# A change to a kernel

A Trainium2 kernel in raw Bass. Each change is traced through the code before it is run; then its result is given, and at the end why.

## The inputs

From the reference program:

~~~python
kernel_name = 'mk_gps_d1_gnn_r8_c18a45'
~~~

The reference program's inputs, by name, type and shape:

~~~text
x: float32 [6250, 256]
src: int32 [100000]
dst: int32 [100000]
L0_gnn_W1l: float32 [256, 256]
L0_gnn_b1: float32 [256]
L0_gnn_W1r: float32 [256, 256]
L0_gnn_W2l: float32 [256, 256]
L0_gnn_b2: float32 [256]
L0_gnn_W2r: float32 [256, 256]
L0_mix_Wqkv: float32 [768, 256]
L0_mix_ln1_g: float32 [256]
L0_mix_ln1_b: float32 [256]
L0_mix_W1: float32 [256, 256]
L0_mix_b1: float32 [256]
L0_mix_W2: float32 [256, 256]
L0_mix_b2: float32 [256]
L0_mix_ln2_g: float32 [256]
L0_mix_ln2_b: float32 [256]
L0_ffn_W1: float32 [256, 1024]
L0_ffn_b1: float32 [1024]
L0_ffn_Wg: float32 [1024, 8]
L0_ffn_bg: float32 [8]
L0_ffn_Wd: float32 [8, 1024, 256]
L0_ffn_bd: float32 [8, 256]
~~~

## The kernel

This version passes the check below. Parts that the changes do not touch are left out, as marked.

~~~python
from contextlib import ExitStack
import concourse.bass as bass
import concourse.mybir as mybir
F32, F16, BF16, I32 = mybir.dt.float32, mybir.dt.float16, mybir.dt.bfloat16, mybir.dt.int32
ALU, ACT, AX = mybir.AluOpType, mybir.ActivationFunctionType, mybir.AxisListType
P = 128
N, C, EDGES = 6250, 256, 100000
CH = C // P
TILES = -(-N // P)
LAST_ROWS = N - (TILES - 1) * P
SC = 4
SUPER = EDGES // (SC * P) + 2
# ... lines 13 to 16 left out
HID, NE = 1024, 8
HJ = HID // P
SLOTS = (N + NE * (P - 1)) // P
EPS_LN, EPS_ATTN = 1e-5, 1e-6
# ... lines 21 to 29 stand in the diff
assert TILES % GROUP == 0
HALVES = [(0, 4), (4, GROUP)]
STORED = [(0, 2), (2, 4), (4, GROUP)]
class Line:
    def __init__(self, sem, names, credit=False):
        self.sem, self.names = sem, list(names)
        self.at = 0
        self.n = len(self.names)
        self.credit = self.n * credit
        assert len(set(self.names)) == self.n
    def done(self, ins, name):
        assert self.names[self.at % self.n] == name, (self.names[self.at % self.n], name)
        self.at += 1
        ins.then_inc(self.sem, 1)
    def skip(self, eng, name):
        assert self.names[self.at % self.n] == name
        self.at += 1
        eng.sem_inc(self.sem, 1)
    def wait(self, eng, name, i, back=0):
        eng.wait_ge(self.sem, i * self.n + (self.credit + self.names.index(name) + 1 - back * self.n))
def turns(eng, n):
    yield True, 0
    with eng.Fori(1, n) as i:
        yield False, i
def chain_names(p):
    return [p + x for x in ("v", "y0", "a1", "b1", "y1", "a2", "b2", "c2", "y2")]
def ln_names(p):
    return [p + "st", p + "ag"] + chain_names(p)
def build(nc, x, srcL, dstL, dst_tail, w, out):
    with ExitStack() as ctx:
        def sb(name, shape, dt=F32):
            return ctx.enter_context(nc.sbuf_tensor(name, shape, dt))
        def sem(name):
            return ctx.enter_context(nc.semaphore(name))
        def dram(name, shape, dt=F32):
            return nc.dram_tensor(name, shape, dt, kind="Internal").ap()
        xh_d = dram("xh_d", [TILES * P, 2 * C], F16)
        hh_d = dram("hh_d", [TILES * P, 2 * C], F16)
# ... lines 68 to 74 stand in the diff
        S = sb("S", [P, NS, SC, P], F16)
        edges = sb("edges", [P, 2, SUPER * SC])
        dsti, dst = edges[:, 0, :].bitcast(I32), edges[:, 1, :]
        ix = sb("ix", [P, RING, SC], I32)
# ... lines 79 to 82 left out
        ident = sb("ident", [P, P])
# ... lines 84 to 91 left out
        mT = sb("mT", [P, CH, P])
# ... lines 93 to 95 left out
        HL = sb("HL", [P, 2 * C], F16)
        w1 = sb("w1", [P, 2, CH, C])
# ... lines 98 to 112 stand in the diff
            a = big[:, used[0]:used[0] + n]
            used[0] += n
# ... lines 115 to 126 left out
        wd = big[:, 0:HJ * NE * C].rearrange("p (j e c) -> p j e c", j=HJ, e=NE)
        abuf = sb("abuf", [P, 6, C])
        mbuf = sb("mbuf", [P, 2080])
        parts = {"xTm": C, "xnS": C, "qS": C, "hTm": C, "m_x1": C, "m_o": C, "KVs": CH * (P + 4), "v1": CH * (P + 1), "zd": HEADS}
        at = 0
        for name, n in parts.items():
            parts[name] = mbuf[:, at:at + n]
            at += n
# ... lines 135 to 143 stand in the diff
        xhl = G.rearrange("p a b c -> p (a b) c")[:, 0:GROUP, :]
        xb = Gf[:, GROUP * C:2 * GROUP * C].rearrange("p (t c) -> p t c", c=C)
# ... lines 146 to 164 left out
        ete = sb("ete", [1, SLOTS, NE - 1])[:]
        etf, et = sb("etf", [1, SLOTS]), sb("et", [1, SLOTS], I32)
        prob = sb("prob", [P, TILES])
        OL = Gf[:, 0:GROUP * P].rearrange("p (t r) -> p t r", r=P)
# ... lines 169 to 177 stand in the diff
        FR = B7
        d_x = [sem(f"d_x{g}") for g in range(GROUP)]
        d_edges, d_w, d_ck, s_x, s_gb2, d_fbd = (sem(n) for n in ("d_edges", "d_w", "d_ck", "s_x", "s_gb2", "d_fbd"))
# ... lines 181 to 186 stand in the diff
        v_setup = Line(sem("v_setup"), [f"s{i}" for i in range(200)])
        s_tab, s_const, s_ck, s_lmax, s_onehot, s_var = (sem(n) for n in ("s_tab", "s_const", "s_ck", "s_lmax", "s_onehot", "s_var"))
        passed = {n: sem("passed_" + n) for n in ("SP", "Pool", "DVE", "Activation")}
        def hold(e, name):
            e.sem_inc(passed[name], 1)
# ... lines 192 to 196 left out
        AXN = Line(sem("a_xnT"), ["xnT"], credit=1)
        PN = Line(sem("pe_norm"), ["tr"], credit=1)
        VI = Line(sem("v_item"), ["S"])
        PI = Line(sem("pe_item"), ["sum"], credit=NS)
        v_zero = sem("v_zero")
        VM1 = Line(sem("v_mean1"), ["cnt", "rc", "lo", "mean"])
        AM1 = Line(sem("a_meanT1"), ["mT"])
        VB1 = Line(sem("v_hidden1"), ["hi", "hlo"], credit=2)
        AH1 = Line(sem("a_hiddenT1"), ["hT"], credit=2)
        VR1 = Line(sem("v_res1"), ["res"], credit=4)
        AX1 = Line(sem("a_xT1"), ["xT"])
        AR1 = Line(sem("a_relu1"), ["relu"], credit=2)
        PT1 = Line(sem("pe_tr1"), ["tr1"])
# ... lines 210 to 212 left out
        AM2 = Line(sem("a_meanT2"), ["mT"])
        VX2 = Line(sem("v_x2"), ["x2"] + ln_names("G") + ["xf"])
        VL2 = Line(sem("v_lg2"), ["lg"], credit=4)
# ... lines 216 to 225 stand in the diff
        PMA = Line(sem("pe_mixa"), ["kv", "q"], credit=1)
        PAC = Line(sem("pe_acc"), ["acc"], credit=1)
        v_kv = Line(sem("v_kv"), [f"s{i}" for i in range(20)])
        PMt = Line(sem("pe_att"), ["t"])
        PMB = Line(sem("pe_mlp"), ["tr", "w1", "w2"], credit=1)
        AS2 = Line(sem("a_s2"), ["s2"], credit=2)
        AMB = Line(sem("a_mlp"), ["x1T0", "x1T1", "gl0", "gl1"])
        VD = Line(sem("v_ln"), ["st2", "ag2", "den", "rc", "tz", "s", "st1", "ag1"] + chain_names("")
                  + ["n1", "n2", "res"], credit=2)
        v_rt = Line(sem("v_rt"), [f"s{i}" for i in range(200)])
# ... lines 236 to 249 stand in the diff
            def step(ins, name):
                line.done(ins, p + name)
                line.wait(eng, p + name, i)
            step(eng.tensor_scalar(v, var, EPS_LN, None, ALU.add), "v")
# ... lines 254 to 261 left out
        def layer_norm(eng, line, i, p, x_in):
            line.done(eng.bn_stats(lnt[:, 16:22], x_in), p + "st")
            line.wait(eng, p + "st", i)
            hold(eng, "DVE")
            line.done(eng.bn_aggr(lnt[:, 0:2], lnt[:, 16:22]), p + "ag")
            line.wait(eng, p + "ag", i)
            rstds(eng, line, i, p)
# ... lines 269 to 281 left out
        def part(e, t, back, do):
            if isinstance(t, int):
                if 0 <= t - back < TILES:
                    do(t - back)
            elif back == 0:
                do(t)
            else:
                with e.If(t > back - 1):
                    do(within(e, (t - back) & 63, TILES - 1 - back))
        def matmuls(eng, out_ap, pairs):
            for n, (a, b) in enumerate(pairs):
                ins = eng.matmul(out_ap, a, b, start=(n == 0), stop=(n == len(pairs) - 1))
            return ins
# ... lines 295 to 301 stand in the diff
                if g == 1:
                    e.dma_start(dsti, dstL).then_inc(d_edges, 16)
# ... lines 304 to 309 left out
                else:
                    e.dma_start(res[:, lo_t:hi_t - 1, 0:C],
                                x[lo_t * P:(hi_t - 1) * P, :].rearrange("(t p) c -> p t c", p=P)).then_inc(d_x[g], 16)
                    e.dma_start(res[0:LAST_ROWS, hi_t - 1, 0:C], x[(hi_t - 1) * P:N, :]).then_inc(d_x[g], 16)
# ... lines 314 to 319 left out
            e.dma_start(tv[:], ck_d.partition_broadcast(P)).then_inc(d_ck, 16)
            def half(a):
                return a.rearrange("(h p) o -> p h o", p=P)
            loads = [(w1l, half(w["w1lT"])), (w1r, half(w["w1rT"])), (w2l, half(w["w2lT"])), (w2r, half(w["w2rT"])),
                     *((bias_f[:, n * C:n * C + C], w[b].partition_broadcast(3)) for n, b in enumerate(("gb1", "gb2", "mb2"))),
                     (wq, half(w["wqkvT"])[:, :, 0:C]), (wkv, half(w["wqkvT"])[:, :, C:3 * C]),
                     (mw1, half(w["mw1T"])), (mw2, half(w["mw2T"])),
                     (lnT[:, 0:CH], w["ln1_gL"]), (lnT[:, CH:2 * CH], w["ln1_bL"]),
# ... lines 328 to 334 stand in the diff
                for n, (a, b) in enumerate(STORED):
                    VL.wait(e, "lo", g * GROUP + (b - 1))
                    hold(e, "SP")
                    at = bass.ds(g * (GROUP * P) + a * P, (b - a) * P)
                    e.dma_start(xh_d[at, :].rearrange("(t p) c -> p t c", p=P), xhl[:, a:b, :]).then_inc(d_xst[n], 16)
                    e.dma_start(xn_d[at, :].rearrange("(t p) c -> p t c", p=P), xb[:, a:b, :]).then_inc(d_xst[n], 16)
            def indices(c, r):
                e.dma_start(ix[:, r, :], srcL[:, bass.ds(c * SC, SC)]).then_inc(d_ix[r], 16)
# ... lines 343 to 363 left out
            EVERY = SUPER // RING // NE
            with e.Fori(0, NE) as k:
                with e.Fori(0, EVERY) as b:
# ... lines 367 to 379 stand in the diff
            e.iota(ii[:, 0:P], pattern=[[1, P]], base=0, channel_multiplier=0).then_inc(p_const, 1)
# ... lines 381 to 384 left out
            for layer in range(2):
                table = (xh_d, hh_d)[layer]
                if layer == 0:
                    for u in range(len(STORED)):
                        e.wait_ge(d_xst[u], OPENED + 32 * (TILES // GROUP))
                    PN.wait(e, "tr", TILES - 1)
                    e.wait_ge(d_edges, 32)
                    e.wait_ge(s_tab, 1)
                else:
                    e.wait_ge(d_h, 3 * OPENED + 16 * TILES)
                def gather(c, r, turn, tile=None):
                    if tile is not None:
                        e.wait_ge(PI.sem, c + tile + (PI.credit + 1 - RING + layer * ITEMS))
                        hold(e, "Pool")
                    e.wait_ge(d_ix[r], turn * 16 + (-(-(SUPER - r) // RING) * layer + 1) * 16)
# ... lines 400 to 407 left out
                with e.Fori(1, SUPER // RING) as b:
                    w = e.value_load(free_words[0:1, bass.ds(b - 1, 1)], min_val=0, max_val=(1 << 24) - 1)
                    for r in range(RING):
                        gather(b * RING + r, r, b, within(e, (w >> (6 * r)) & 63, TILES - 1))
                w = e.value_load(free_words[0:1, SUPER // RING - 1:SUPER // RING], min_val=0, max_val=(1 << 24) - 1)
# ... lines 413 to 453 stand in the diff
            def step(ins):
                v_setup.done(ins, f"s{n_setup[0]}")
# ... lines 456 to 462 stand in the diff
            step(e.tensor_copy(iof[:, 0:P + 3], ii[:]))
            step(e.tensor_scalar(ident[:], iof[:, 0:P], iof[:, P + 2:P + 3], None, ALU.is_equal))
# ... lines 465 to 489 left out
            with e.Fori(0, TILES // GROUP) as g:
                e.wait_ge(s_x, g + 1)
                hold(e, "DVE")
                for u in range(GROUP):
                    e.bn_stats(st6[:, bass.ds(g * GROUP + u, 1), :].rearrange("p a c -> p (a c)"),
                               res[:, bass.ds(g * GROUP + u, 1), 0:C].rearrange("p a c -> p (a c)")).then_inc(v_st, 1)
# ... lines 496 to 523 left out
            with e.Fori(0, TILES // GROUP) as g:
                for u in range(GROUP):
                    i = g * GROUP + u
                    stored = [n for n, (a, b) in enumerate(STORED) if a <= u < b][0]
                    e.wait_ge(d_xst[stored], g * 32 + OPENED)
                    e.wait_ge(PN.sem, g * GROUP + PN.credit)
# ... lines 530 to 535 left out
            def split(line_step, parts, left, t):
                for n in range(2):
                    line_step(e.tensor_copy(t, left))
                    line_step(e.scalar_tensor_tensor(left, t, minus[:, n:n + 1], left, ALU.mult, ALU.add))
# ... lines 540 to 546 stand in the diff
                for u, (k, t, c, last) in enumerate(items):
                    g = k + layer * ITEMS
                    e.wait_ge(PI.sem, g + (PI.credit + 1 - nu))
# ... lines 550 to 553 left out
            def tile_mean(line, t):
                rc = RC[:, bass.ds(t, 1)]
                line.done(e.tensor_scalar(lo[:], AGG[:, C:2 * C], rc, None, ALU.mult), "lo")
                line.wait(e, "lo", t)
# ... lines 558 to 560 left out
            def finish1(t, g, mix_done):
# ... lines 562 to 568 left out
                def hidden(t):
                    AR1.wait(e, "relu", t)
                    e.wait_ge(d_h, t * 16 + 3 * OPENED)
                    VB1.done(e.tensor_copy(HL[:, 0:C], hb[:]), "hi")
                    VB1.wait(e, "hi", t)
                    VB1.done(e.tensor_tensor(HL[:, C:2 * C], hb[:], HL[:, 0:C], ALU.subtract), "hlo")
# ... lines 575 to 577 left out
                    VR1.done(e.tensor_tensor(res_tile(t), res_tile(t), FR[:, 0:C], ALU.add), "res")
# ... lines 579 to 581 left out
            for first, i in turns(e, TILES):
                items = body_items(e, i, 0, ITEMS_A, 0)
                one_hots(items, 0)
                if not first:
                    PAC.wait(e, "acc", i, 1)
# ... lines 587 to 602 left out
            for h in range(CH):
                acc = B6[:, h * (P + 1):(h + 1) * (P + 1)]
# ... lines 605 to 669 left out
                step("res", mo(lambda: e.scalar_tensor_tensor(res_tile(i - 2), m_t[:], lnt[:, 7:8], res_tile(i - 2),
                                                              ALU.mult, ALU.add)))
# ... lines 672 to 700 left out
                    VX2.done(e.tensor_scalar(m_t[:], res_tile(t), lnt[:, 0:1], lnt[:, 6:7], ALU.subtract, ALU.mult), "xf")
                def logits(t):
                    PL2.wait(e, "lg", t)
                    VL2.done(e.tensor_copy(LG[:, bass.ds(t, 1), :].rearrange("p a e -> p (a e)"), B6[:, 0:NE]), "lg")
# ... lines 705 to 797 left out
            nodes, probs, there = (FT[:, k * SLOTS:(k + 1) * SLOTS] for k in range(3))
            rt(e.tensor_copy(node_g[:], nodes))
            rt(e.tensor_scalar(place[:], there, -float(NO_ROW), float(NO_ROW), ALU.mult, ALU.add))
            rt(e.tensor_tensor(place[:], place[:], nodes, ALU.add))
# ... lines 802 to 830 stand in the diff
            e.wait_ge(s_var, 1)
            e.activation(sd[:], mv[:, :, 1], ACT.Sqrt, bias=epsb[:, 0:1]).then_inc(a_setup, 1)
            def transposed(i, u):
                PN.wait(e, "tr", i)
# ... lines 835 to 848 left out
            def finish1(t):
                def relu(t):
                    PH1.wait(e, "h", t)
                    VB1.wait(e, "hlo", t, 1)
                    AR1.done(e.activation(hb[:], FO[:, 0:C], ACT.Relu), "relu")
                def store(t):
                    VB1.wait(e, "hlo", t)
                    e.dma_start(hh_d[bass.ds(t * P, P), :], HL[:]).then_inc(d_h, 16)
                def meanT(t):
                    PT1.wait(e, "tr1", t)
                    AM1.done(e.activation(mT[:], FT[:, 0:C].rearrange("p (h t) -> p h t", h=CH), ACT.Copy), "mT")
                def hiddenT(t):
                    PB1.wait(e, "tr2", t)
                    AH1.done(e.activation(hT[:], FH.rearrange("p (h t) -> p h t", h=CH), ACT.Copy), "hT")
# ... lines 863 to 865 left out
                part(e, t, 0, lambda t: xT_copy(AX1, xTs[:], t))
                part(e, t, 2, store)
            def finishes(items):
                for k, t, c, last in items:
# ... lines 870 to 875 stand in the diff
                VMA.wait(e, "k", i, 1)
                AMA.done(e.activation(ek, B4[:, 0:C], ACT.Exp), "ek")
                AMA.done(e.activation(rk, B4[:, 0:C], ACT.Relu), "rk")
                PAC.wait(e, "acc", i, 1)
                AMA.done(e.activation(v1[:, :, 0:P], B4[:, C:2 * C].rearrange("p (h t) -> p h t", h=CH), ACT.Copy), "v")
                PMA.wait(e, "q", i)
# ... lines 882 to 884 left out
                VMA.wait(e, "q", i, 1)
# ... lines 886 to 888 left out
                VMA.wait(e, "q", i)
                e.dma_start(qT_d[bass.ds(i * P, P), :], qb).then_inc(d_q, 16)
            e.wait_ge(d_q, OPENED + 16 * TILES)
            for u in range(len(STORED)):
                e.wait_ge(d_xst[u], OPENED + 32 * (TILES // GROUP))
            def load_b(i):
                e.dma_start(xnS, xn_d[bass.ds(i * P, P), :]).then_inc(d_lx, 16)
                e.dma_start(qS, qT_d[bass.ds(i * P, P), :].rearrange("p (h t) -> p h t", h=CH)).then_inc(d_lq, 16)
            load_b(0)
            def next_loads(i):
                VD.wait(e, "s", i)
                PMt.wait(e, "t", i)
                load_b(i + 1)
            def turn_b(i, stage):
                if stage >= 2:
                    PMB.wait(e, "w2", i - 2)
                    VD.wait(e, "n2", i, 1)
                    AS2.done(e.activation(m_o, B6[:, 0:C], ACT.Copy), "s2")
                if stage >= 1 and stage <= 3:
                    PMB.wait(e, "tr", i - 1)
                    for h in range(CH):
                        AMB.done(e.activation(x1T[:, h, :], B5[:, h * P:(h + 1) * P], ACT.Identity, scale=lnT[:, h:h + 1],
                                              bias=lnT[:, CH + h:CH + h + 1]), f"x1T{h}")
                items = body_items(e, i, 1, ITEMS_B, TILES * ITEMS_A) if stage <= 2 else []
                finishes(items[0:1])
                if stage >= 1 and stage <= 3:
                    PMB.wait(e, "w1", i - 1)
# ... lines 916 to 931 left out
            PMB.wait(e, "w2", TILES - 1)
# ... lines 933 to 958 stand in the diff
                for k, t, c, last in body_items(e, i, 2, ITEMS_2, 0):
                    with e.If(last == 1):
                        finish2(t)
            for t in range(TILES, TILES + 2):
# ... lines 963 to 973 stand in the diff
            with e.Fori(0, TILES // GROUP) as g:
                for u in range(GROUP):
                    i = g * GROUP + u
                    VN.wait(e, "xn", i)
                    e.wait_ge(AXN.sem, g * GROUP + (u - 1 if u else 0) + AXN.credit)
                    for h in range(CH):
                        ins = e.transpose(pb[4 + u % 2][:, h * P:(h + 1) * P], xb[:, u, h * P:(h + 1) * P], ident[:])
# ... lines 981 to 983 left out
            AXN.wait(e, "xnT", TILES - 1)
            e.wait_ge(s_gb2, 1)
# ... lines 986 to 991 left out
            def add_item(item, u, layer):
# ... lines 993 to 996 left out
                for j in range(SC):
# ... lines 998 to 1000 left out
                    ins = e.matmul(AGG[:], S[:, u, j, :], G[:, bass.ds(slot, 1), j, :].rearrange("p a c -> p (a c)"),
                                   start=False, stop=False, skip_group_check=True)
                PI.done(ins, "sum")
            def transposes(bank, off, a):
                for h in range(CH):
                    ins = e.transpose(bank[:, off + h * P:off + (h + 1) * P], a[:, h * P:(h + 1) * P], ident[:])
                return ins
            def finish1(t):
                def tr2(t):
                    AR1.wait(e, "relu", t)
                    AH1.wait(e, "hT", t, 1)
                    PB1.done(transposes(FT, C, hb), "tr2")
                def out1(t):
# ... lines 1014 to 1019 left out
                    for h in range(CH):
                        ins = e.matmul(FO[:, 0:C], mT[:, h, :], w1l[:, h, :], start=False, stop=(h == CH - 1))
# ... lines 1022 to 1027 left out
                def tr1(t):
# ... lines 1029 to 1041 left out
            def accumulate(i):
                VMA.wait(e, "k", i)
                AMA.wait(e, "v", i)
                for h in range(CH):
                    ins = e.matmul(B6[:, h * (P + 1):(h + 1) * (P + 1)], kb[:, h * P:(h + 1) * P], v1[:, h, :],
                                   start=False, stop=False, skip_group_check=True)
                PAC.done(ins, "acc")
            for first, i in turns(e, TILES):
# ... lines 1050 to 1055 left out
                for d in range(CH):
                    ins = matmuls(e, B5[:, d * P:(d + 1) * P], [(wq[:, h, d * P:(d + 1) * P], xTm[:, h, :]) for h in range(CH)])
# ... lines 1058 to 1061 left out
            def turn_b(i, stage):
                mlp, items = stage in (1, 2, 3), None
                if stage <= 2:
                    e.wait_ge(d_lq, i * 16 + 16)
                    VD.wait(e, "tz", i, 1)
                    for h in range(CH):
                        ins = e.matmul(B4[:, h * (P + 4):(h + 1) * (P + 4)], qS[:, h, :], KVs[:, h, :], start=True, stop=True)
                    PMt.done(ins, "t")
                if mlp:
                    VD.wait(e, "n1", i - 1)
# ... lines 1072 to 1074 left out
                if mlp:
                    AMB.wait(e, "x1T1", i - 1)
                    for d in range(CH):
                        ins = matmuls(e, B5[:, d * P:(d + 1) * P], [(mw1[:, h, d * P:(d + 1) * P], x1T[:, h, :]) for h in range(CH)])
# ... lines 1079 to 1081 left out
                if mlp:
                    AMB.wait(e, "gl1", i - 1)
                    AS2.wait(e, "s2", i - 2) if stage > 1 else None
                    out2 = [(hTm[:, h, :], mw2[:, h, :], B6[:, 0:C]) for h in range(CH)] + [(ones3[:], mb2, B6[:, 0:C])]
                    out2 += [(x1T[:, h, :], ident[:], B6[:, h * P:(h + 1) * P]) for h in range(CH)]
                    for n, (a, b, o) in enumerate(out2):
                        ins = e.matmul(o, a, b, start=(n == 0), stop=(n == len(out2) - 1), skip_group_check=True)
# ... lines 1089 to 1091 left out
            with e.Fori(2, TILES) as i:
                turn_b(i, 2)
            for t in range(TILES, TILES + 3):
# ... lines 1095 to 1116 stand in the diff
                    VM2.wait(e, "mean", t)
# ... lines 1118 to 1126 stand in the diff
            for t in range(TILES, TILES + 3):
                finish2(t)
# ... lines 1129 to 1131 left out
            e.matmul(B5[:, 0:TILES * NE], ones16[:], e16, start=True, stop=True).then_inc(pe_rt, 1)
            clear(FT[:, 0:3 * SLOTS])
            with e.Fori(0, TILES // GROUP) as g:
                for h, (a, b) in enumerate(HALVES):
                    VP.wait(e, f"prob{h}", g)
                    for u in range(a, b):
                        ins = e.matmul(FT[:, 0:3 * SLOTS], OL[:, u, :], RH[:, u, :, :].rearrange("p k s -> p (k s)"),
                                       start=False, stop=False, skip_group_check=True)
                    PP.done(ins, f"sum{h}")
# ... lines 1141 to 1164 stand in the diff
    from concourse.bass_utils import run_bass_kernel_spmd
    a = {k: np.asarray(v) for k, v in inputs.items()}
# ... lines 1167 to 1169 left out
    laid = {
        "x": a["x"],
        "srcL": src.reshape(SUPER * SC, P).T, "dstL": dst.reshape(SUPER * SC, P).T,
        "dst_tail": dst[SC * P - 1::SC * P],
        "w1lT": a["L0_gnn_W1l"].T, "w1rT": a["L0_gnn_W1r"].T, "w2lT": a["L0_gnn_W2l"].T, "w2rT": a["L0_gnn_W2r"].T,
        "gb1": a["L0_gnn_b1"], "gb2": a["L0_gnn_b2"],
# ... lines 1176 to 1182 stand in the diff
    arrays, ap = {}, {}
    for name, v in laid.items():
# ... lines 1185 to 1191 left out
~~~

## The check

Each version is built for the chip and then run in the instruction-level simulator with its race detector on. The run must end, and the outputs must be finite and agree with the reference within bounds. A version can fail by a data race, a semaphore race, a deadlock, NaN or inf, wrong values, a read of memory that it has not written, or a refusal by the build. The simulator fills memory that was never written with NaN and refuses most reads of bytes that still belong to an earlier tile.

## Change 1, to the kernel above

~~~diff
--- before.py
+++ after.py
@@ -21,9 +21,11 @@
 ITEMS_A, ITEMS_B, ITEMS_2 = 2, 3, 5
 NS = ITEMS_2
 NO_ROW = 1 << 20
-SPLIT_AT = 8
-RB_SLOTS = 4
-assert SLOTS % RB_SLOTS == 0
+SPLIT_AT = 3
+RB_SLOTS = 8
+OB_SLOTS = 4
+HROW = HID + C
+assert SLOTS % RB_SLOTS == 0 and RB_SLOTS % OB_SLOTS == 0
 OPENED = 16
 assert ITEMS == TILES * (ITEMS_A + ITEMS_B) == TILES * ITEMS_2
 GROUP = 7
@@ -68,7 +70,7 @@
         xn_d = dram("xn_d", [(TILES + 1) * P, C])
         qT_d = dram("qT_d", [(TILES + 1) * P, C])
         ck_d = dram("ck_d", [2 * P])
-        x2_d = dram("x2_d", [TILES * P, C])
+        hx_d = dram("hx_d", [TILES * P, HROW])
         res = sb("res", [P, TILES, C])
         big = sb("big", [P, 16640])
         G = sb("G", [P, RING, SC, 2 * C], F16)
@@ -98,15 +100,15 @@
         w1l, w1r = w1[:, 0], w1[:, 1]
         w2l, w2r = (sb(f"w{n}", [P, CH, C]) for n in ("2l", "2r"))
         fbd = w1[0:3].rearrange("p a h c -> p (a h c)").bitcast(BF16).rearrange("p (e c) -> p e c", e=NE)
-        BIAS = 3 * C + NE
-        bias_f, bias_t, bias = sb("bias_f", [3, BIAS]), sb("bias_t", [3, BIAS], BF16), sb("bias", [3, BIAS], BF16)
-        gb1, gb2, mb2, fbg = (bias[:, n * C:min(n * C + C, BIAS)] for n in range(4))
+        BIAS = 3 * C + HID + NE
+        bias_t, bias = sb("bias_t", [3, BIAS // 2], BF16), sb("bias", [3, BIAS], BF16)
+        gb1, gb2, mb2 = (bias[:, n * C:n * C + C] for n in range(3))
+        fb1, fbg = bias[:, 3 * C:3 * C + HID], bias[:, 3 * C + HID:]
         b2_f = sb("b2_f", [3, C])
         minus = sb("minus", [3, 2])
         ones3 = sb("ones3", [3, P], BF16)
         fw1 = sb("fw1", [P, CH, HID])
         fwg = sb("fwg", [P, HJ, NE])
-        fb1 = sb("fb1", [P, HJ])
         lnt = sb("lnt", [P, 28])
         used = [0]
         def carve(n, shape):
@@ -135,9 +137,12 @@
         assert at <= 2080
         xTm, qS, hTm, KVs, v1 = (parts[n].rearrange("p (h t) -> p h t", h=CH) for n in ("xTm", "qS", "hTm", "KVs", "v1"))
         xnS, m_x1, m_o, zd = (parts[n] for n in ("xnS", "m_x1", "m_o", "zd"))
-        fbd_f, fbd_t = mbuf[0:3, 0:NE * C], w2r[0:3].rearrange("p h c -> p (h c)").bitcast(BF16)
+        bias_f = mbuf[0:3, 0:BIAS]
+        fbd_f, fbd_t = big[0:3, 0:NE * C], w2r[0:3].rearrange("p h c -> p (h c)").bitcast(BF16)
         ek, rk, kb, eq, rq, qb = (abuf[:, n, :] for n in range(6))
         HT = abuf[:, 0:4, :].rearrange("p a b -> p (a b)").rearrange("p (j t) -> p j t", j=HJ)
+        Hb = mbuf[:, 0:HID]
+        HT2 = mbuf[:, HID:2 * HID].rearrange("p (j t) -> p j t", j=HJ)
         x1T = sb("x1T", [P, CH, P])
         m_s, m_t = (sb(n, [P, C]) for n in ("m_s", "m_t"))
         Gf = G.rearrange("p a b c -> p (a b c)").bitcast(F32)
@@ -169,9 +174,8 @@
         RH = Gf[:, GROUP * P:GROUP * (P + 3 * SLOTS)].rearrange("p (t k s) -> p t k s", k=3, s=SLOTS)
         node_g, node_s = sb("node_g", [P, SLOTS], I32), sb("node_s", [P, SLOTS], I32)
         prob_s, place = sb("prob_s", [P, SLOTS]), sb("place", [P, SLOTS])
-        ixt = sb("ixt", [P, 2, RB_SLOTS], I32)
-        RB = Gf[:, 0:RB_SLOTS * C].rearrange("p (t c) -> p t c", c=C)
-        o_sb = Gf[:, RB_SLOTS * C:2 * RB_SLOTS * C].rearrange("p (t c) -> p t c", c=C)
+        RB = res.rearrange("p a c -> p (a c)")[:, 0:RB_SLOTS * HROW].rearrange("p (t c) -> p t c", c=HROW)
+        o_sb = Gf[:, 0:OB_SLOTS * C].rearrange("p (t c) -> p t c", c=C)
         pb = [ctx.enter_context(nc.psum_tensor(f"bank{i}", [P, 512], F32)) for i in range(8)]
         AGG, CNT, FT, FO, B4, B5, B6, B7 = pb
         FH = FT[:, C:2 * C]
@@ -181,6 +185,7 @@
         d_xst = [sem(f"d_xst{n}") for n in range(len(STORED))]
         d_g = [sem(f"d_g{r}") for r in range(RING)]
         d_h, d_q, d_lx, d_lq, d_wd, d_store2 = (sem(n) for n in ("d_h", "d_q", "d_lx", "d_lq", "d_wd", "d_store2"))
+        d_sth = sem("d_sth")
         s_ready = sem("s_ready")
         d_ix = [sem(f"d_ix{r}") for r in range(RING)]
         p_setup = sem("p_setup")
@@ -216,10 +221,12 @@
         PT2 = Line(sem("pe_tr2"), ["tr1"])
         PO2 = Line(sem("pe_o2"), ["o"])
         PX2 = Line(sem("pe_x2"), ["tr"], credit=2)
-        PG2 = Line(sem("pe_hid2"), [f"h{j}" for j in range(HJ)])
+        PG2 = Line(sem("pe_hid2"), ["h0", "h1"])
+        PQ2 = Line(sem("pe_hidT2"), ["t0", "t1"], credit=1)
         PL2 = Line(sem("pe_lg2"), ["lg"], credit=3)
         AT2 = Line(sem("a_x2T"), ["xT"])
-        AG2 = Line(sem("a_hid2"), [f"g{j}" for j in range(HJ)], credit=1)
+        AG2 = Line(sem("a_hid2"), ["g0", "g1"], credit=1)
+        AH2 = Line(sem("a_hidT2"), ["e0", "e1"], credit=1)
         AXA = Line(sem("a_xTA"), ["xT"])
         AMA = Line(sem("a_mixa"), ["ek", "rk", "v", "eq", "rq"], credit=1)
         VMA = Line(sem("v_mixa"), ["one", "k", "q"], credit=1)
@@ -236,14 +243,14 @@
         pe_rt, a_rt, s_et = sem("pe_rt"), sem("a_rt"), sem("s_et")
         VP = Line(sem("v_perm"), [x + h for h in "01" for x in ("row", "tile", "node", "prob")])
         PP = Line(sem("pe_perm"), ["sum0", "sum1"])
-        s_perm, s_fbd, p_ixt = sem("s_perm"), sem("s_fbd"), sem("p_ixt")
+        s_perm, s_fbd = sem("s_perm"), sem("s_fbd")
         d_rb = [sem(f"d_rb{u}") for u in range(RB_SLOTS)]
-        d_out = [sem(f"d_out{u}") for u in range(RB_SLOTS)]
-        VT = Line(sem("v_tail"), ln_names("T") + ["xf"])
-        VO = Line(sem("v_out"), ["o"], credit=1)
-        AT = Line(sem("a_tail"), ["xT"] + [f"g{j}" for j in range(HJ)], credit=1)
-        PT = Line(sem("pe_tail"), ["tr"] + [f"h{j}" for j in range(HJ)], credit=1)
-        PY = Line(sem("pe_y"), ["y"], credit=1)
+        d_out = [sem(f"d_out{u}") for u in range(OB_SLOTS)]
+        VT = Line(sem("v_tailT"), ["e1"], credit=2)
+        VO = Line(sem("v_out"), ["o"], credit=2)
+        AT = Line(sem("a_tailT"), ["e0"], credit=2)
+        PT = Line(sem("pe_tailT"), ["t0", "t1"])
+        PY = Line(sem("pe_y"), ["y"], credit=2)
         def rstds(eng, line, i, p, n=1):
             var, v, y, c, d = (lnt[:, 1:2 * n:2], *(lnt[:, 2 * k:2 * k + n] for k in (2, 3, 4, 5)))
             k2 = 0.375 ** 0.5
@@ -295,7 +302,7 @@
         block = ctx.enter_context(nc.Block())
         @block.sync
         def _(e):
-            for n, s in enumerate([d_h, d_q, *d_xst]):
+            for n, s in enumerate([d_h, d_q, d_sth, *d_xst]):
                 e.dma_start(scrap[:, n:n + 1], dst_tail[0:1].unsqueeze(0)).then_inc(s, 3 * OPENED if s is d_h else OPENED)
             e.dma_start(tv.bitcast(I32)[:, 0:SUPER], dst_tail.partition_broadcast(P)).then_inc(d_edges, 16)
             for g in range(GROUP):
@@ -328,7 +335,8 @@
                      (lng2, w["ln2_g"].partition_broadcast(P)), (b2_f[:], w["ln2_b"].partition_broadcast(3)),
                      (mb1, w["mb1L"]),
                      (fw1[:], half(w["fw1"])), (fwg[:], w["fwg"].rearrange("(j p) e -> p j e", p=P)),
-                     (fb1[:], w["fb1L"]), (bias_f[:, 3 * C:], w["fbg"].partition_broadcast(3))]
+                     (bias_f[:, 3 * C:3 * C + HID], w["fb1"].partition_broadcast(3)),
+                     (bias_f[:, 3 * C + HID:], w["fbg"].partition_broadcast(3))]
             for a, b in loads:
                 e.dma_start(a[:] if not isinstance(a, bass.AP) else a, b).then_inc(d_w, 16)
             with e.Fori(0, TILES // GROUP) as g:
@@ -367,13 +375,14 @@
                     relay(1, k * EVERY + b)
                 PMB.wait(e, "w2", TILES - 1)
                 VD.wait(e, "res", TILES + 1)
+                e.wait_ge(s_fbd, 1)
                 e.dma_start(wd[:, :, bass.ds(k, 1), :].rearrange("p j a c -> p j (a c)"),
                             w["fwd"][bass.ds(k, 1)].rearrange("a (j p) c -> p (a j) c", p=P)).then_inc(d_wd, 16)
             for b in range(NE * EVERY, SUPER // RING):
                 relay(1, b, b == SUPER // RING - 1)
             relay_rest(1)
-            for u in range(RB_SLOTS):
-                e.wait_ge(d_out[u], 16 * (SLOTS // RB_SLOTS))
+            for u in range(OB_SLOTS):
+                e.wait_ge(d_out[u], 16 * (SLOTS // OB_SLOTS))
         @block.gpsimd
         def _(e):
             e.memset(res[:, TILES - 1, :], 0.0).then_inc(p_setup, 1)
@@ -413,41 +422,23 @@
                 for r in range(SUPER % RING):
                     gather(SUPER // RING * RING + r, r, SUPER // RING, within(e, (w >> (6 * r)) & 63, TILES - 1))
             e.wait_ge(d_store2, 16 * TILES)
+            e.wait_ge(d_sth, OPENED + 16 * TILES)
             e.wait_ge(s_perm, 1)
-            def index_x(kind, i, u):
-                table = (node_g, node_s)[kind]
-                e.tensor_copy(ixt[:, kind, u:u + 1], table[:, bass.ds(i, 1)]).then_inc(p_ixt, 1)
-            def gather_x(i, u):
-                e.indirect_dma_start(RB[:, u, :], None, x2_d, bass.IndirectOffsetOnAxis(ap=ixt[:, 0, u:u + 1], axis=0)
+            def gather_h(i):
+                u = i % RB_SLOTS
+                e.indirect_dma_start(RB[:, u, :], None, hx_d, bass.IndirectOffsetOnAxis(ap=node_g[:, i:i + 1], axis=0)
                                      ).then_inc(d_rb[u], 16)
-            def scatter(i, u):
-                e.indirect_dma_start(out, bass.IndirectOffsetOnAxis(ap=ixt[:, 1, u:u + 1], axis=0),
+            def scatter(i):
+                u = i % OB_SLOTS
+                e.indirect_dma_start(out, bass.IndirectOffsetOnAxis(ap=node_s[:, i:i + 1], axis=0),
                                      o_sb[:, u, :], None, bounds_check=N - 1, oob_is_err=False).then_inc(d_out[u], 16)
-            for u in range(RB_SLOTS):
-                index_x(0, u, u)
-                e.wait_ge(p_ixt, u + 1)
-                gather_x(u, u)
-            with e.Fori(1, SLOTS // RB_SLOTS) as jj:
-                for u in range(RB_SLOTS):
-                    i = jj * RB_SLOTS + u
-                    VO.wait(e, "o", i, RB_SLOTS)
-                    hold(e, "Pool")
-                    index_x(0, i, u)
-                    with e.If(jj > 1):
-                        e.wait_ge(d_out[u], (jj - 1) * 16)
-                        hold(e, "Pool")
-                    index_x(1, (jj - 1) * RB_SLOTS + u, u)
-                    e.wait_ge(p_ixt, jj * (2 * RB_SLOTS) + (2 * u + 2 - RB_SLOTS))
-                    hold(e, "Pool")
-                    scatter(i - RB_SLOTS, u)
-                    gather_x(i, u)
-            for u in range(RB_SLOTS):
-                i = SLOTS - RB_SLOTS + u
+            for i in range(RB_SLOTS):
+                gather_h(i)
+            for i in range(SLOTS):
                 VO.wait(e, "o", i)
-                e.wait_ge(d_out[u], (SLOTS // RB_SLOTS - 1) * 16)
-                index_x(1, i, u)
-                e.wait_ge(p_ixt, 2 * SLOTS - RB_SLOTS + u + 1)
-                scatter(i, u)
+                scatter(i)
+                if i + RB_SLOTS < SLOTS:
+                    gather_h(i + RB_SLOTS)
         @block.vector
         def _(e):
             n_setup = [0]
@@ -456,7 +447,7 @@
                 v_setup.wait(e, f"s{n_setup[0]}", 0)
                 n_setup[0] += 1
             e.sem_inc(PI.sem, PI.credit)
-            for l in (AXN, PN, VB1, AH1, VR1, AR1, VL2, PX2, PL2, AG2, AMA, VMA, PMA, PAC, PMB, AS2, VD, VO, AT, PT, PY):
+            for l in (AXN, PN, VB1, AH1, VR1, AR1, VL2, PX2, PL2, PQ2, AG2, AH2, AMA, VMA, PMA, PAC, PMB, AS2, VD, VO, VT, AT, PY):
                 e.sem_inc(l.sem, l.credit)
             e.wait_ge(p_const, 5)
             step(e.tensor_copy(iota16[:], ii[:, 0:P]))
@@ -540,7 +531,9 @@
                 line_step(e.tensor_copy(parts, left))
             e.wait_ge(d_w, 16 * 20)
             step(e.tensor_tensor(bias_f[:, C:2 * C], bias_f[:, C:2 * C], b2_f[:], ALU.add))
-            split(step, bias[:], bias_f[:], bias_t[:])
+            for n in range(2):
+                a = slice(n * (BIAS // 2), (n + 1) * (BIAS // 2))
+                split(step, bias[:, a], bias_f[:, a], bias_t[:])
             e.sem_inc(s_gb2, 1)
             def one_hots(items, layer):
                 nu = len(items)
@@ -802,29 +795,31 @@
             rt(e.tensor_copy(node_s[:], place[:]))
             e.sem_inc(s_perm, 1)
             rt(e.tensor_copy(prob_s[:], probs))
-            def normed(i, u, turn):
-                e.wait_ge(d_rb[u], turn * 16 + 16)
-                layer_norm(e, VT, i, "T", RB[:, u, :])
-                PT.wait(e, "tr", i, 1)
-                VT.done(e.tensor_scalar(m_t[:], RB[:, u, :], lnt[:, 0:1], lnt[:, 6:7], ALU.subtract, ALU.mult), "xf")
+            def evacuate(i, u):
+                PT.wait(e, "t1", i)
+                PY.wait(e, "y", i, 2)
+                VT.done(e.tensor_copy((HT, HT2)[u % 2][:, HJ // 2:, :].rearrange("p j t -> p (j t)"), (B5, B7)[u % 2][:]), "e1")
             def result(i, u, turn):
                 PY.wait(e, "y", i)
                 if turn is not None:
-                    e.wait_ge(d_out[u], turn * 16)
-                VO.done(e.scalar_tensor_tensor(o_sb[:, u, :], B6[:, 0:C], prob_s[:, bass.ds(i, 1)], RB[:, u, :],
-                                               ALU.mult, ALU.add), "o")
+                    e.wait_ge(d_out[u % OB_SLOTS], turn)
+                    hold(e, "DVE")
+                VO.done(e.scalar_tensor_tensor(o_sb[:, u % OB_SLOTS, :], (B6, FT)[u % 2][:, 0:C],
+                                               prob_s[:, bass.ds(i, 1)], RB[:, u, HID:HROW], ALU.mult, ALU.add), "o")
+            per = 16 * (RB_SLOTS // OB_SLOTS)
             for first, jj in turns(e, SLOTS // RB_SLOTS):
                 for u in range(RB_SLOTS):
                     i = jj * RB_SLOTS + u
-                    normed(i, u, jj)
+                    evacuate(i, u)
                     if u > 0:
-                        result(i - 1, u - 1, None if first else jj)
+                        v = u - 1
+                        if v >= OB_SLOTS:
+                            result(i - 1, v, jj * per + 16 * (v // OB_SLOTS))
+                        else:
+                            result(i - 1, v, None if first else jj * per)
                     elif not first:
-                        with e.If(jj > 1):
-                            e.wait_ge(d_out[RB_SLOTS - 1], (jj - 1) * 16)
-                            hold(e, "DVE")
-                        result(i - 1, RB_SLOTS - 1, None)
-            result(SLOTS - 1, RB_SLOTS - 1, SLOTS // RB_SLOTS - 1)
+                        result(i - 1, RB_SLOTS - 1, jj * per - 16)
+            result(SLOTS - 1, RB_SLOTS - 1, 16 * (SLOTS // OB_SLOTS) - 16)
         @block.scalar
         def _(e):
             e.wait_ge(s_const, 1)
@@ -870,6 +865,7 @@
                     with e.If(last == 1):
                         finish1(t)
             AXN.wait(e, "xnT", TILES - 1)
+            e.wait_ge(s_gb2, 1)
             xT_copy(AXA, xTm, 0)
             with e.Fori(0, TILES) as i:
                 PMA.wait(e, "kv", i)
@@ -933,26 +929,36 @@
             VD.wait(e, "res", TILES + 1)
             PB1.wait(e, "r2", TILES - 1)
             e.dma_start(fbd_f, w["fbd"].rearrange("e c -> (e c)").partition_broadcast(3)).then_inc(d_fbd, 16)
-            def gelus(line, pe, i):
-                for j in range(HJ):
-                    pe.wait(e, f"h{j // 4 * 4 + 3}", i)
-                    line.done(e.activation(HT[:, j, :], pb[4 + j // 4][:, (j % 4) * P:(j % 4 + 1) * P], ACT.Gelu,
-                                           bias=fb1[:, j:j + 1]), f"g{j}")
             def finish2(t):
+                def meanT(t):
+                    PT2.wait(e, "tr1", t)
+                    AM2.done(e.activation(mT[:], FT[:, 0:C].rearrange("p (h t) -> p h t", h=CH), ACT.Copy), "mT")
+                def xT(t):
+                    PX2.wait(e, "tr", t)
+                    AT2.done(e.activation(x1T[:], FH.rearrange("p (h t) -> p h t", h=CH), ACT.Copy), "xT")
+                def hiddenT(t):
+                    PL2.wait(e, "lg", t, 1)
+                    for b in range(2):
+                        PQ2.wait(e, f"t{b}", t)
+                        AH2.done(e.activation(HT[:, b * 4:b * 4 + 4, :].rearrange("p j t -> p (j t)"),
+                                              (CNT, B7)[b][:], ACT.Copy), f"e{b}")
                 def hid(t):
-                    PX2.wait(e, "tr", t)
-                    AT2.done(e.activation(x1T[:], B7[:, 0:C].rearrange("p (h t) -> p h t", h=CH), ACT.Copy), "xT")
-                    PL2.wait(e, "lg", t, 1)
-                    gelus(AG2, PG2, t)
+                    PQ2.wait(e, "t1", t, 1)
+                    e.wait_ge(d_sth, t * 16 + OPENED)
+                    for b in range(2):
+                        PG2.wait(e, f"h{b}", t)
+                        AG2.done(e.activation(Hb[:, b * 512:b * 512 + 512], pb[4 + b][:], ACT.Gelu), f"g{b}")
+                    AG2.wait(e, "g1", t)
+                    hold(e, "Activation")
+                    e.dma_start(hx_d[bass.ds(t * P, P), 0:HID], Hb).then_inc(d_sth, 16)
                 def store(t):
                     VX2.wait(e, "x2", t)
                     hold(e, "Activation")
-                    e.dma_start(x2_d[bass.ds(t * P, P), :], res[:, bass.ds(t, 1), :].rearrange("p a c -> p (a c)")
+                    e.dma_start(hx_d[bass.ds(t * P, P), HID:HROW], res[:, bass.ds(t, 1), :].rearrange("p a c -> p (a c)")
                                 ).then_inc(d_store2, 16)
-                def meanT(t):
-                    PT2.wait(e, "tr1", t)
-                    AM2.done(e.activation(mT[:], FT[:, 0:C].rearrange("p (h t) -> p h t", h=CH), ACT.Copy), "mT")
                 part(e, t, 1, meanT)
+                part(e, t, 2, xT)
+                part(e, t, 3, hiddenT)
                 part(e, t, 2, hid)
                 part(e, t, 1, store)
             with e.Fori(0, TILES) as i:
@@ -963,11 +969,12 @@
                 finish2(t)
             e.wait_ge(s_lmax, 1)
             e.activation(LG[:], LG[:], ACT.Exp).then_inc(a_rt, 1)
-            with e.Fori(0, SLOTS) as i:
-                PT.wait(e, "tr", i)
-                AT.done(e.activation(x1T[:], B7[:, 0:C].rearrange("p (h t) -> p h t", h=CH), ACT.Copy), "xT")
-                PY.wait(e, "y", i, 1)
-                gelus(AT, PT, i)
+            for first, jj in turns(e, SLOTS // 2):
+                for u in range(2):
+                    i = jj * 2 + u
+                    PT.wait(e, "t0", i)
+                    PY.wait(e, "y", i, 2)
+                    AT.done(e.activation((HT, HT2)[u][:, 0:HJ // 2, :].rearrange("p j t -> p (j t)"), (B4, FO)[u][:], ACT.Copy), "e0")
         @block.tensor
         def _(e):
             e.wait_ge(s_const, 1)
@@ -1095,22 +1102,29 @@
                 finish1(t)
             turn_b(TILES, 3)
             VR1.wait(e, "res", TILES - 1)
-            def hidden(pe, xt, act, i):
-                xt.wait(e, "xT", i)
-                for j in range(HJ):
-                    if j % 4 == 0:
-                        act.wait(e, f"g{j + 3}", i, 1)
-                    pe.done(matmuls(e, pb[4 + j // 4][:, (j % 4) * P:(j % 4 + 1) * P],
-                                    [(fw1[:, h, j * P:(j + 1) * P], x1T[:, h, :]) for h in range(CH)]), f"h{j}")
             def finish2(t):
                 def out2(t):
                     AM2.wait(e, "mT", t)
                     PO2.done(matmuls(e, FO[:, 0:C], [(mT[:, h, :], w2l[:, h, :]) for h in range(CH)]), "o")
                 def trx(t):
                     VX2.wait(e, "xf", t)
-                    PX2.done(transposes(B7, 0, m_t), "tr")
+                    PX2.done(transposes(FT, C, m_t), "tr")
+                def hidden(t):
+                    AT2.wait(e, "xT", t)
+                    for b in range(2):
+                        n = slice(b * 512, b * 512 + 512)
+                        AG2.wait(e, f"g{b}", t, 1)
+                        PG2.done(matmuls(e, pb[4 + b][:], [(ones3[:], fb1[:, n])] + [(x1T[:, h, :], fw1[:, h, n]) for h in range(CH)]),
+                                 f"h{b}")
+                def hiddenT(t):
+                    for b in range(2):
+                        AG2.wait(e, f"g{b}", t)
+                        AH2.wait(e, f"e{b}", t, 1)
+                        for q in range(4):
+                            ins = e.transpose((CNT, B7)[b][:, q * P:(q + 1) * P], Hb[:, (b * 4 + q) * P:(b * 4 + q + 1) * P], ident[:])
+                        PQ2.done(ins, f"t{b}")
                 def logits(t):
-                    AG2.wait(e, f"g{HJ - 1}", t)
+                    AH2.wait(e, "e1", t)
                     VL2.wait(e, "lg", t, 1)
                     PL2.done(matmuls(e, B6[:, 0:NE], [(HT[:, j, :], fwg[:, j, :]) for j in range(HJ)] + [(ones3[:], fbg)]), "lg")
                 def tr1(t):
@@ -1118,9 +1132,10 @@
                     clear(AGG[:])
                     PT2.done(transposes(FT, 0, mean), "tr1")
                 part(e, t, 2, trx)
+                part(e, t, 3, hiddenT)
                 part(e, t, 1, out2)
+                part(e, t, 2, hidden)
                 part(e, t, 3, logits)
-                part(e, t, 2, lambda t: hidden(PG2, AT2, AG2, t))
                 part(e, t, 0, tr1)
             with e.Fori(0, TILES) as i:
                 items_of(body_items(e, i, 2, ITEMS_2, 0), range(ITEMS_2), 1, finish2)
@@ -1141,24 +1156,37 @@
             e.wait_ge(d_wd, 16 * NE)
             e.wait_ge(s_fbd, 1)
             e.wait_ge(s_et, 1)
-            def y(i, ex):
-                VO.wait(e, "o", i, 1)
+            def slotT(i, u, turn):
+                e.wait_ge(d_rb[u], turn * 16 + 16)
+                for b in range(2):
+                    (AT, VT)[b].wait(e, ("e0", "e1")[b], i, 2)
+                    for q in range(4):
+                        ins = e.transpose(((B4, B5), (FO, B7))[u % 2][b][:, q * P:(q + 1) * P],
+                                          RB[:, u, (b * 4 + q) * P:(b * 4 + q + 1) * P], ident[:])
+                    PT.done(ins, f"t{b}")
+            def y(i, u, ex):
+                VO.wait(e, "o", i, 2)
+                acc = (B6, FT)[u % 2][:, 0:C]
                 for j in range(HJ):
-                    AT.wait(e, f"g{j}", i)
-                    e.matmul(B6[:, 0:C], HT[:, j, :], wd[:, j, bass.ds(ex, 1), :].rearrange("p a c -> p (a c)"),
+                    if j == 0:
+                        AT.wait(e, "e0", i)
+                    elif j == HJ // 2:
+                        VT.wait(e, "e1", i)
+                    e.matmul(acc, (HT, HT2)[u % 2][:, j, :], wd[:, j, bass.ds(ex, 1), :].rearrange("p a c -> p (a c)"),
                              start=(j == 0), stop=False)
-                PY.done(e.matmul(B6[:, 0:C], ones3[:], fbd[:, bass.ds(ex, 1), :].rearrange("p a c -> p (a c)"),
+                PY.done(e.matmul(acc, ones3[:], fbd[:, bass.ds(ex, 1), :].rearrange("p a c -> p (a c)"),
                                  start=False, stop=True), "y")
             def expert(i):
                 return e.value_load(et[0:1, bass.ds(i, 1)], min_val=0, max_val=NE - 1)
-            for first, i in turns(e, SLOTS):
-                ex = None if first else expert(i - 1)
-                VT.wait(e, "xf", i)
-                PT.done(transposes(B7, 0, m_t), "tr")
-                if not first:
-                    y(i - 1, ex)
-                hidden(PT, AT, AT, i)
-            y(SLOTS - 1, expert(SLOTS - 1))
+            for first, jj in turns(e, SLOTS // RB_SLOTS):
+                for u in range(RB_SLOTS):
+                    i = jj * RB_SLOTS + u
+                    before = not (first and u == 0)
+                    ex = expert(i - 1) if before else None
+                    slotT(i, u, jj)
+                    if before:
+                        y(i - 1, (u - 1) % RB_SLOTS, ex)
+            y(SLOTS - 1, RB_SLOTS - 1, expert(SLOTS - 1))
 def kernel(**inputs):
     import numpy as np
     import concourse.bacc as bacc
@@ -1176,7 +1204,7 @@
         "wqkvT": a["L0_mix_Wqkv"].T, "mw1T": a["L0_mix_W1"].T, "mw2T": a["L0_mix_W2"].T,
         "ln1_gL": a["L0_mix_ln1_g"].reshape(CH, P).T, "ln1_bL": a["L0_mix_ln1_b"].reshape(CH, P).T, "ln2_g": a["L0_mix_ln2_g"], "ln2_b": a["L0_mix_ln2_b"],
         "mb1L": a["L0_mix_b1"].reshape(CH, P).T, "mb2": a["L0_mix_b2"],
-        "fw1": a["L0_ffn_W1"], "fb1L": a["L0_ffn_b1"].reshape(HJ, P).T,
+        "fw1": a["L0_ffn_W1"], "fb1": a["L0_ffn_b1"],
         "fwg": a["L0_ffn_Wg"], "fbg": a["L0_ffn_bg"], "fwd": a["L0_ffn_Wd"], "fbd": a["L0_ffn_bd"],
     }
     nc = bacc.Bacc("TRN2", target_bir_lowering=False, num_devices=1)
~~~

### Trace

1. Hunks in order.
- Constants: SPLIT_AT 3, RB_SLOTS 8, OB_SLOTS 4, HROW 1280.
- `x2_d` becomes `hx_d`, which holds hidden plus x2.
- `bias_f` moves into `mbuf`, `fb1` becomes a bias row, and `fbd_f` moves to `big`. `Hb` and `HT2` lie in `mbuf`.
- `RB` moves onto `res`, and `o_sb` to the start of `Gf`.
- New `d_sth`; Lines PG2, PQ2, AG2, AH2, VT, AT, PT, VO and PY are new or reshaped.
- SP opens `d_sth` and waits for `s_fbd`. Pool's tail is unrolled.
- DVE: credits, the bias split in halves, `evacuate` and `result`.
- ACT: wait for `s_gb2`, a new `finish2`, and a new tail.
- PE: new `finish2` and tail. Host: `fb1` unpacked.

2. Does `bias_f` in `mbuf` collide? BIAS = 768+1024+8 = 1800. The parts end at 256, 512, 768, 1024, 1280, 1536, then KVs at 1800, so `v1` starts exactly at 1800. ACT waits for `s_gb2` before writing `xTm`, and DVE increments it after both split halves. Each half is 900 columns, the width of `bias_t`. The load count is unchanged, two entries for two, so `16 * 20` holds. Any early memset of KVs would be in left-out lines.

3. `fbd_f` in `big` overlaps `wd`. SP now has `e.wait_ge(s_fbd, 1)` before the `wd` load. ACT issues the `fbd` load after the last `w2`, `res` and `r2`. The DVE split that raises `s_fbd` is left out. SBUF use shrinks, since the fp32 bias tensor is gone.

4. `RB` needs 8*1280 = 10240 words of the 12544 in `res`. Pool waits for all of `d_store2`, for `d_sth` at 16+784, and for `s_perm`, so the x2 stores have read `res` first. `gather_h(i+8)` follows `VO` of i. That result also follows y(i), which PE issues after slotT(i) has read the same slot. This reuse is ordered.

5. `o_sb` counts. SLOTS = 56. In a middle trip jj=3, v=2, i=26: slot 2 has had i = 2,6,...,22, which is 6 scatters or 96, and the wait is 3*32 = 96. For v=5, i=29: slot 1 has had 7, which is 112, and the wait is 96+16. The last, i=55, has 13 earlier scatters, and the wait is 16*14-16 = 208. All agree.

6. Tail lines. AT, VT, VO and PY each have one name and credit 2, so `wait(..., i, 2)` asks i+1, and i=0 passes on the credit. PT has two names and no credit: t0 of i is 2i+1. ACT runs 28 pairs, covering 56 slots. `y` of odd slots writes FT after `e1`, which DVE issues after the `prob_s` copy, so the old FT contents have been read.

7. Is `Hb` safe in layer 2? Before writing tile t, ACT waits for PQ2 `t1` of t-1 and for `d_sth >= t*16+16`. Those cover the transposes that read it and the store of t-1. AG2 `g1` is waited for before the new store. This closes.

8. Does FT now collide? Call t on PE runs trx(t-2), hiddenT(t-3), out2(t-1), hidden(t-2), logits(t-3), tr1(t). `trx` writes FH while ACT's meanT(t-1) may be reading FT[:,0:C] of the same bank. PE's AM2 wait comes later, in out2(t-1). The printed wait is VX2 `xf` of t-2, which shows no dependence on ACT's meanT(t-1). The Trainium skill's PSUM page says two engines in one bank and quadrant at once collide even at disjoint columns. In time, ACT's preceding store(t-2) waits only for `x2`, while DVE still has the whole normalisation chain to run before `xf`, so the copy probably ends first. This is a possible conflict, not a certain one. The reverse, ACT's xT(t-2) against tr1(t), is closed by PE's AT2 wait.

9. Steady order for deadlock. ACT's call t runs meanT(t-1), xT(t-2), hiddenT(t-3), hid(t-2), store(t-1).
- PE's hiddenT(t-3) needs `g` of t-3, made in ACT's call t-1.
- ACT's hiddenT(t-3) needs `lg` of t-4, made in PE's call t-1.
- PE's logits(t-3) needs `e1` of t-3, made in ACT's same call, before `hid`.
No cycle appears in the steady part. In the first trips `part` skips back=3 until t=3.

10. The last trips. TILES = 49. PE drains with `for t in range(TILES, TILES + 3)`, so t = 49, 50, 51. Its hiddenT handles 46, 47, 48, and so does logits. ACT's drain loop is the unchanged `for t in range(TILES, TILES + 2):`, standing directly above the `finish2(t)` that opens the next ACT hunk. Its calls are t = 49 and 50 only. The old ACT stages had backs 1 and 2, which this drained. The new `part(e, t, 3, hiddenT)` handles 46 and 47 there, and tile 48 would need t = 51.

11. Does anything else supply it? AH2 has two names and credit 2. DVE adds 2 and ACT adds two for each of tiles 0 to 47, so the semaphore ends at 2+96 = 98. PE's logits(48) executes `AH2.wait(e, "e1", t)`, which asks 48*2+2+2 = 100. AH2 is otherwise incremented nowhere in the changed code. Before that, PE's hiddenT(48) needs AH2 `e1` of 47 (98), which passes, and AG2 of 48 from ACT's call 50, which also passes. So PE reaches logits(48) and stops.

12. The consequences follow. DVE's `PL2.wait(e, "lg", 48)` is never met, so the logits are incomplete and the routing work behind `s_lmax` cannot start. ACT leaves its loop and blocks on `s_lmax`. Pool blocks on `s_perm`. No engine can move. The name assertions in `Line.done` check order only, so the missing final tile builds without complaint.

13. Weighing. The missing ACT hiddenT(48) stops the run on every schedule. The FT bank overlap of step 8 depends on timing, and the printed order makes actual overlap unlikely. The forecast is that the kernel builds, runs layer 2 nearly to its end, and hangs with PE waiting for 100 on `a_hidT2` at 98.

Verdict before the run: it deadlocks (chance of passing: 3 in 100).

### Result

The version failed with a data race.

~~~text
PsumBankConflict: PSUM bank conflict (core 0): PE WRITE(bank2) and the earlier Activation READ(bank2) both use PSUM bank 2, partitions 0-31, and nothing orders them: the earlier instruction is Activation instruction #1034 and engine PE is only synchronized with Activation instructions through #1032.
Prior Instruction I-6667 : ACT Activation wait:S[pe_tr2]>=R[Activation_tmp_6664] out=[dt.float32@mT_set:[[256, 128], [1, 256]]] in=[dt.float32@bank2_set:[[512, 128], [1, 256]], 0, 1, 0] func=ActivationFunctionType.Copy  update:S[a_meanT2]++1
Current Instruction I-9212 :  PE Matmult wait:S[v_x2]>=R[PE_tmp_9209] out=[dt.float32@bank2_set+256:[[512, 128], [1, 128]]] in=[dt.float32@ident_set:[[128, 128], [1, 128]], dt.float32@m_t_set:[[256, 128], [1, 128]]] start_tensor_calc=True stop_tensor_calc=True is_transpose=True tile_size=(128, 128) tile_position=(0, 0) 
~~~

## Trying a fix

Step 8 found it: PE I-9212 is `trx` of t-2 into FH, Activation I-6667 is `meanT` of t-1, #1034 against known #1032, in bank2. PE needs mT of t-1 earlier. Steps 10 and 11 add ACT's missing third drain call.

~~~diff
--- before.py
+++ after.py
@@ -966,5 +966,5 @@
                     with e.If(last == 1):
                         finish2(t)
-            for t in range(TILES, TILES + 2):
+            for t in range(TILES, TILES + 3):
                 finish2(t)
             e.wait_ge(s_lmax, 1)
@@ -1132,4 +1132,5 @@
                     clear(AGG[:])
                     PT2.done(transposes(FT, 0, mean), "tr1")
+                part(e, t, 1, lambda t: AM2.wait(e, "mT", t))
                 part(e, t, 2, trx)
                 part(e, t, 3, hiddenT)
~~~

PE now sees ACT's copy out of bank 2 before `trx`. That copy needs only `tr1` of the previous PE call, so no cycle arises; at call 50 the wait is skipped and call 49 covers tile 48. ACT's call 51 raises `a_hidT2` to 100. Moving `out2` instead could overwrite FO before x2 is read. The main remaining risk is a second fault in the tail, which has not yet run. Chance of passing: 79 in 100.

The patched version passed the check.

The run confirms both hunks together; neither was run alone, nor was the patched version run on a chip. The patch cures the fault and gives up the overlap of `meanT` with `trx` and `hiddenT`. "That copy needs only `tr1`" is true of its own wait only: ACT's previous call must finish first, including `h1` of t-3 from PE's previous call. The FO remark guesses at left-out DVE lines.

## Why change 1 failed

The deciding rule, in the message and in the Trainium skill's PSUM page, goes by bank and partitions, not by columns: a TensorE write and a ScalarE read of one bank and quadrant need an order between them, even at disjoint columns. Before the change the x transposes went to B7, a different bank from the FT that `meanT` reads.

On a chip. By the skill page the hardware does not arbitrate such an overlap: a collision raises an error and mostly corrupts the read. Whether the two overlap in time is not run.

The drain has its own rule: ACT's last call must reach `TILES - 1` plus the largest `back` among its own `part` stages, here 48 + 3 = 51.

The trace in hindsight. Step 8 found the exact pair, then discounted it: "the copy probably ends first. This is a possible conflict, not a certain one." Likely timing was taken as a defence. The check fails when, in the message's words, "nothing orders them", and the step had already shown that the `AM2` wait comes too late. That recurs in early calls, whereas the hang needs the last tile, so step 13's ranking was wrong.

The hang of steps 10 to 12 holds on recount, but no run showed it: the conflict came first, and the patched version drains ACT through `range(TILES, TILES + 3)`.

Step 6 is loose: y(1) writes FT at j = 0, before its own `e1` wait. What protects it is y(0), issued earlier, whose `VT` wait asks 0+2+1 = 3, so slot 0's `e1` is done; slotT(2), also issued before y(1), asks the same 2+2+1-2 = 3.

To carry over. When a PSUM result moves to other columns of a bank in use, find what orders it against every other engine's access to the same quadrants of that bank: for an earlier access, a wait before the new write; for a later one, a wait before that access. A race detector needs that order, so an argument from likely timing closes nothing.
